# A change to a kernel

A Trainium2 kernel in raw Bass. Each change is traced through the code before it is run; then its result is given, and at the end why.

## The inputs

From the reference program:

~~~python
kernel_name = 'mk_macaron_d1_jaxref_r4_c71fda'
_drawn_inputs = setup_inputs
def setup_inputs(seed: int=0):
    np.random.seed(seed)
    _w = jnp.asarray
    def _L0_attn_setup():
        import jax, jax.numpy as jnp
        import numpy as np
        D_MODEL = 256
        key = jax.random.key(seed)
        kx, kq, kk, kv, ko = jax.random.split(key, 5)
        s = 1.0 / np.sqrt(D_MODEL)
        return {'x': jax.random.normal(kx, (4, 1024, D_MODEL), dtype=jnp.float32), 'W_q': jax.random.normal(kq, (D_MODEL, D_MODEL), dtype=jnp.float32) * s, 'W_k': jax.random.normal(kk, (D_MODEL, D_MODEL), dtype=jnp.float32) * s, 'W_v': jax.random.normal(kv, (D_MODEL, D_MODEL), dtype=jnp.float32) * s, 'W_o': jax.random.normal(ko, (D_MODEL, D_MODEL), dtype=jnp.float32) * s}
    _L0_attn_in = _L0_attn_setup()
    def _L0_ffn_setup():
        import jax, jax.numpy as jnp
        import numpy as np
        B, S, H, FF, E = (4, 1024, 256, 1024, 8)
        EPS = 1e-05
        key = jax.random.key(seed)
        ks = jax.random.split(key, 8)
        std = 0.02
        return {'x': jax.random.normal(ks[0], (B, S, H), jnp.float32), 'norm_weight': jnp.ones((H,), jnp.float32), 'router_w': jax.random.normal(ks[1], (E, H), jnp.float32) * std, 'router_b': jnp.zeros((E,), jnp.float32), 'fc1_w': jax.random.normal(ks[2], (E, FF, H), jnp.float32) * std, 'fc1_b': jnp.zeros((E, FF), jnp.float32), 'fc2_w': jax.random.normal(ks[3], (E, H, FF), jnp.float32) * std, 'fc2_b': jnp.zeros((E, H), jnp.float32)}
    _L0_ffn_in = _L0_ffn_setup()
    _d = {'L0_attn_x': _L0_attn_in['x'], 'L0_attn_W_q': _L0_attn_in['W_q'], 'L0_attn_W_k': _L0_attn_in['W_k'], 'L0_attn_W_v': _L0_attn_in['W_v'], 'L0_attn_W_o': _L0_attn_in['W_o'], 'L0_ffn_norm_weight': _L0_ffn_in['norm_weight'], 'L0_ffn_router_w': _L0_ffn_in['router_w'], 'L0_ffn_router_b': _L0_ffn_in['router_b'], 'L0_ffn_fc1_w': _L0_ffn_in['fc1_w'], 'L0_ffn_fc1_b': _L0_ffn_in['fc1_b'], 'L0_ffn_fc2_w': _L0_ffn_in['fc2_w'], 'L0_ffn_fc2_b': _L0_ffn_in['fc2_b']}
    _x0 = _d['L0_attn_x']
    _d['L0_attn_x'] = jax.random.normal(jax.random.fold_in(jax.random.key(seed), 1), (32, 512, 256), dtype=_x0.dtype)
    del _x0
    return _d
def setup_inputs(seed=0):
    import zlib
    import numpy as np
    out = dict(_drawn_inputs(seed))
    spreads = {'L0_ffn_norm_weight': (1.0, 0.2),
     'L0_ffn_router_b': (0.0, 0.525),
     'L0_ffn_fc1_b': (0.0, 0.276),
     'L0_ffn_fc2_b': (0.0, 0.1)}
    factors = {}
    for name, (base, spread) in spreads.items():
        noise = np.random.default_rng([zlib.crc32(name.encode()), seed]).standard_normal(out[name].shape)
        drawn = base * np.exp(spread * noise) if base else spread * noise
        out[name] = jnp.asarray(drawn.astype(out[name].dtype))
    for name, factor in factors.items():
        out[name] = (out[name] * factor).astype(out[name].dtype)
    return out
~~~

## The kernel

This version passes the check below. Parts that the changes do not touch are left out, as marked.

~~~python
from contextlib import ExitStack
import concourse.bass as bass
from concourse import mybir
from concourse.alu_op_type import AluOpType as ALU
F32 = mybir.dt.float32
F16 = mybir.dt.float16
BF16 = mybir.dt.bfloat16
I32 = mybir.dt.int32
U32 = mybir.dt.uint32
U8 = mybir.dt.uint8
ACT = mybir.ActivationFunctionType
AX = mybir.AxisListType
class Steps:
    def __init__(self, engine, sem):
        self.engine, self.sem, self.n = engine, sem, 0
    def done(self, instruction):
# ... lines 17 to 20 left out
    def link(self, instruction):
        self.done(instruction)
        self.sync()
def repeat(engine, steps, body, count, last=None, once=None):
# ... lines 25 to 37 left out
def wait(engine, sem, value):
    if not isinstance(value, int) or value > 0:
        engine.wait_ge(sem, value)
def macaron(nc, x, wq, wk, wv, wo_t, norm_w, router_t, router_b, fc1_t, fc1_b, fc2_t, fc2_b, out):
    P = 128
    B, S, D = x.shape
    T = B * S
# ... lines 45 to 47 left out
    KD = D // P
    KF = FF // P
    TG = S // P
    NG = T // S
    NC = CAP // S
# ... lines 53 to 58 left out
    SCORE = 1.0 / (D ** 0.5 * WS)
# ... lines 60 to 66 left out
    RING = 4
# ... lines 68 to 72 left out
    x1_d = nc.dram_tensor("x1_d", [T, D], F32).ap()
    z_d = nc.dram_tensor("z_d", [T, D], F32).ap()
    gate_d = nc.dram_tensor("gate_d", [NE * T, 1], F32).ap()
    def group(d, g):
        return d.rearrange("(g j p) d -> g p j d", p=P, j=TG)[g]
    ctx = ExitStack()
    with ctx:
        def sb(name, shape, dt, stack=ctx):
            return stack.enter_context(nc.sbuf_tensor(name, shape, dt))
        def sem(name):
            return ctx.enter_context(nc.semaphore(name))
# ... lines 84 to 87 left out
        ones_h = sb("ones_h", [P, P], F16)
        before = sb("before", [P, P], F32)
# ... lines 90 to 92 left out
        slot_row = sb("slot_row", [P, SLOTS * P], F16)
# ... lines 94 to 110 left out
        rw_h = sb("rw_h", [P, KD, NE], F16)
        rw_l = sb("rw_l", [P, KD, NE], F16)
        g_h = sb("g_h", [P, KD, D], F16)
        g_l = sb("g_l", [P, KD, D], F16)
        m_h = sb("m_h", [P, KD, D], F16)
        m_l = sb("m_l", [P, KD, D], F16)
        logits = sb("logits", [P, NT, NE], F32)
        mv = sb("mv", [P, RING, TG, 2], F32)
        bst = sb("bst", [P, RING, TG, 6], F32)
        nt = sb("nt", [P, 7, RING, TG], F32)
        zs = sb("zs", [P, RING, TG], F32)
        zb = sb("zb", [P, RING, TG], F32)
        ffn = ExitStack()
        w1_st = sb("w1_st", [P, KD, FF], F32, ffn)
        w2_st = sb("w2_st", [P, KF, D], F32, ffn)
        b2_st = sb("b2_st", [P, D], F32, ffn)
        w1_h = sb("w1_h", [P, 2, KD, FF], F16, ffn)
        w1_l = sb("w1_l", [P, 2, KD, FF], F16, ffn)
        w2_h = sb("w2_h", [P, 2, KF, D], F16, ffn)
        w2_l = sb("w2_l", [P, 2, KF, D], F16, ffn)
        b2_h = sb("b2_h", [P, D], F16, ffn)
        b2_l = sb("b2_l", [P, D], F16, ffn)
        b2_r = sb("b2_r", [P, 2, D], F16, ffn)
# ... lines 134 to 136 left out
        counts = sb("counts", [P, NE, P], F16, ffn)
        counts_now = sb("counts_now", [P, P], F16, ffn)
        first = sb("first", [P, NE, 1], F32, ffn)
        last_of = sb("last_of", [P, NE, 1], F32, ffn)
        tile_of = sb("tile_of", [P, SLOTS * P], F16, ffn)
        below = sb("below", [P, SLOTS * P], F16, ffn)
        seen = sb("seen", [P, NC, P], F16, ffn)
# ... lines 144 to 149 left out
        xe = sb("xe", [P, 2, TG, D], F32, shared)
        xt_h = sb("xt_h", [P, 2, KD, S], F16, shared)
        xt_l = sb("xt_l", [P, 2, KD, S], F16, shared)
        hf = sb("hf", [P, HF, S], F32, shared)
        hid_h = sb("hid_h", [P, 2, KF, S], F16, shared)
        hid_l = sb("hid_l", [P, 2, KF, S], F16, shared)
        ys = sb("ys", [P, 2, TG, D], F32, shared)
# ... lines 157 to 181 left out
        keys = [sb("key_1", [P, NE * P], F16, rout), sb("key_2", [P, NE * P], F16, rout)]
        byte = sb("byte", [P, 2, NE * P], F16, rout)
        thr_m = sb("thr_m", [P, P], F32, rout)
        rout.close()
        ffn.close()
        att = ExitStack()
        wst = sb("wst", [P, 4, KD, D], F32, att)
        xin = sb("xin", [P, WIDE, TG, D], F32, att)
        zz = sb("zz", [P, 2, TG, D], F32, att)
        zt_h = sb("zt_h", [P, 2, KD, S], F16, att)
        zt_l = sb("zt_l", [P, 2, KD, S], F16, att)
        u_h = sb("u_h", [P, KD, S], F16, att)
        u_l = sb("u_l", [P, KD, S], F16, att)
        v_h = sb("v_h", [P, TG, D], F16, att)
        v_l = sb("v_l", [P, TG, D], F16, att)
        pr = sb("pr", [P, TG, S], F32, att)
        pt_h = sb("pt_h", [P, 2, S], F16, att)
# ... lines 199 to 206 stand in the diff
        rinv = sb("rinv", [P, TG], F32, att)
        att.close()
        ps = [ctx.enter_context(nc.psum_tensor(f"ps{i}", [P, 2, 512], F32)) for i in range(4)]
        def bank(i):
            return ps[i // 2][:, i % 2, :]
        s_phase = sem("s_phase")
        s_pool, s_dve, s_act = sem("s_pool"), sem("s_dve"), sem("s_act")
        s_const, s_small, s_split = sem("s_const"), sem("s_small"), sem("s_split")
        s_wst = sem("s_wst")
        s_gm, s_gmh = sem("s_gm"), sem("s_gmh")
        s_in = [sem(f"s_in{i}") for i in range(WIDE)]
        s_mv, s_scale, s_z = sem("s_mv"), sem("s_scale"), sem("s_z")
        s_zst = [sem("s_zst0"), sem("s_zst1")]
        s_x2st = [sem("s_x2st0"), sem("s_x2st1")]
        s_tp, s_th, s_tl = sem("s_tp"), sem("s_th"), sem("s_tl")
        s_lg, s_lge = sem("s_lg"), sem("s_lge")
# ... lines 223 to 227 left out
        s_gate, s_gate_d = sem("s_gate"), sem("s_gate_d")
        s_weight = [sem(f"s_weight{c}") for c in range(NC)]
        s_bytes = sem("s_bytes")
        s_exp, s_pt, s_route, s_prr, s_cnt, s_tot = (sem(n) for n in ("s_exp", "s_pt", "s_route", "s_prr", "s_cnt", "s_tot"))
        s_w1d, s_w2d, s_b2d = sem("s_w1d"), sem("s_w2d"), sem("s_b2d")
        s_w1h, s_w1, s_w2h, s_w2 = sem("s_w1h"), sem("s_w1"), sem("s_w2h"), sem("s_w2")
        s_xe = [sem("s_xe0"), sem("s_xe1")]
        s_sc = [sem("s_sc0"), sem("s_sc1")]
        s_xt, s_xth, s_xtl = sem("s_xt"), sem("s_xth"), sem("s_xtl")
        s_h, s_gelu, s_hh, s_hl = sem("s_h"), sem("s_gelu"), sem("s_hh"), sem("s_hl")
        s_y, s_ys = sem("s_y"), sem("s_ys")
        s_tiles, s_pick, s_seen = sem("s_tiles"), sem("s_pick"), sem("s_seen")
        s_idx, s_b2 = sem("s_idx"), sem("s_b2")
        s_s, s_max, s_prob = sem("s_s"), sem("s_max"), sem("s_prob")
        s_ptp, s_pth, s_ptl = sem("s_ptp"), sem("s_pth"), sem("s_ptl")
# ... lines 243 to 249 stand in the diff
            return not isinstance(g, int) or 0 <= g < NG
        def turns(engine, turn, steps=None):
            for c in range(RING):
                n0 = steps.n if steps else 0
                turn(c, c)
            per = steps.n - n0 if steps else 0
            with engine.Fori(1, NG // RING) as i:
                for u in range(RING):
                    if steps:
                        steps.n = i * (RING * per) + (n0 + (u - RING + 1) * per)
                    turn(RING * i + u, u)
            if steps:
                steps.n = n0 + per * (NG - RING + 1)
            for c in range(NG, NG + RING):
                turn(c, c % RING)
        def flat(t):
            return t.rearrange("p a b -> p (a b)")
# ... lines 267 to 272 left out
        def _(sp):
            steps = Steps(sp, None)
            for dst, src in ((nw[:, :], norm_w), (rb[:, :], router_b.rearrange("(a e) -> a e", a=1).broadcast_to([P, NE])),
                             (b1[:, :, :], fc1_b),
                             (rw[:, :, :], router_t.rearrange("(k p) e -> p k e", p=P))):
                sp.dma_start(dst, src).then_inc(s_small, 16)
            def attention_weights():
                for dst, src in ((wst[:, 0], wq.rearrange("(k p) e -> p k e", p=P)),
# ... lines 281 to 283 left out
                    sp.dma_start(dst, src).then_inc(s_wst, 16)
            def scan_turns(i):
                for u in range(WIDE):
                    g = WIDE * i + u
                    wait(sp, s_z, g - WIDE + 1)
                    sp.dma_start(xin[:, u], group(xf, g)).then_inc(s_in[u], 16)
                    if on(g - LEAD):
                        z_out(g - LEAD, (u - LEAD) % 2)
            def z_out(g, v):
                sp.wait_ge(s_z, g + 1)
                sp.dma_start(group(z_d, g), zz[:, v]).then_inc(s_zst[v], 16)
            repeat(sp, steps, scan_turns, NG // WIDE, once=attention_weights)
            for g in range(NG - LEAD, NG):
                z_out(g, g % 2)
            sp.dma_start(x1_d.rearrange("(a b) d -> a (b d)", b=8), xf.rearrange("(a b) d -> a (b d)", b=8)).then_inc(s_copy, 16)
            for u in range(2):
                sp.wait_ge(s_zst[u], 16 * (NG // 2))
            stage_end(sp, 1)
            def ffn_loads(layer):
                for e in range(NE):
                    E = e + layer * NE
                    wait(sp, s_w1, KD * E)
                    sp.dma_start(w1_st[:, :, :], fc1_t[e].rearrange("(k p) f -> p k f", p=P)).then_inc(s_w1d, 16)
                    wait(sp, s_w2, 4 * E)
                    wait(sp, s_b2, E)
                    sp.dma_start(w2_st[:, :, :], fc2_t[e].rearrange("(k p) d -> p k d", p=P)).then_inc(s_w2d, 16)
                    sp.dma_start(b2_st[:, :], fc2_b[e].rearrange("(a d) -> a d", a=1).broadcast_to([P, D])).then_inc(s_b2d, 16)
                    if e == 0:
                        sp.wait_ge(s_gate, layer + 1)
# ... lines 313 to 330 stand in the diff
            stage_end(sp, 3)
            ffn_loads(1)
            stage_end(sp, 4)
        @block.gpsimd
        def _(pool):
            steps = Steps(pool, s_pool)
            pool.memset(ident[:, :], 0.0)
            pool.memset(ident_b[:, :], 0.0)
            pool.memset(causal[:, :], 0.0)
            pool.memset(ones[:, :], 1.0)
            pool.memset(ones_h[:, :], 1.0)
            pool.memset(before[:, :], 1.0)
            pool.memset(minus_half[:, :, :], -0.5)
            pool.memset(minus_one[:, :, :], -1.0)
            pool.memset(eps[:, :, :], EPS)
# ... lines 346 to 366 left out
            def row_factors(at, n):
                m, v = mv[:, at:at + n, :, 0], mv[:, at:at + n, :, 1]
                a, r, q, q2, c, r2, minus_m = (nt[:, k, at:at + n, :] for k in range(7))
                steps.done(pool.tensor_tensor(minus_m, m, minus_one[:, 0:n, :], ALU.mult))
# ... lines 371 to 378 left out
            def scan_turns(i):
                for w in range(WIDE // 2):
                    pool.wait_ge(s_mv, (WIDE // 2) * i + (w + 1))
                    wait(pool, s_z, WIDE * i + 2 * (w - 1))
                    row_factors(2 * w % RING, 2).then_inc(s_scale, 1)
            repeat(pool, steps, scan_turns, NG // WIDE)
# ... lines 385 to 427 left out
                gather(N0 + 1)
                gates(layer)
                pool.wait_ge(s_gate_d, 16 * (layer + 1))
                weights(N0)
                weights(N0 + 1)
                pool.wait_ge(s_copy, 16)
                for m in range(LAST + 1):
                    if m + 2 < LAST:
                        gather(N0 + m + 2)
                        weights(N0 + m + 2)
                    if m >= 1:
                        scatter(N0 + m - 1)
                for u in range(2):
                    pool.wait_ge(s_sc[u], 16 * TG * (NC // 2) * NE * (layer + 1))
            gate_sums(0)
# ... lines 443 to 453 stand in the diff
                    row_factors(1, 1).then_inc(s_scale2, 1)
            turns(pool, att_turn, steps)
            stage_end(pool, 3)
            gate_sums(1)
            ffn_rows(1, z_d, outf)
            stage_end(pool, 4)
        @block.scalar
        def _(act):
            steps = Steps(act, s_act)
            def copy(dst, src, **kw):
                return act.activation(dst, src, ACT.Copy, **kw)
            act.wait_ge(s_small, 16 * 4)
            steps.link(copy(nws[:, :], nw[:, :], scale=WS))
            for k in range(KD):
                steps.link(copy(rws[:, k, :], rw[:, k, :], scale=nws[:, k:k + 1]))
                steps.link(copy(rw_h[:, k, :], rws[:, k, :]))
            copy(nbias[:, 0:1], nws[:, 0:1]).then_inc(s_split, 1)
            def attention_weights():
                act.wait_ge(s_gm, 1)
                for n, dst in enumerate((g_h, m_h)):
                    for k in range(KD):
                        last = copy(dst[:, k, :], bank(4 + n)[:, k * D:(k + 1) * D], scale=WS)
                last.then_inc(s_gmh, 1)
            def th(g, u):
                for k in range(KD):
                    act.wait_ge(s_tp, KD * g + (k + 1))
                    if k == 0:
                        wait(act, s_lg, g - 1)
                    copy(zt_h[:, u, k, :], ps[u][:, k, :]).then_inc(s_th, 1)
            def normalise(dst, src, at):
                for t in range(TG):
                    last = act.activation(dst[:, t, :], src[:, t, :], ACT.Identity, bias=zb[:, at, t:t + 1], scale=zs[:, at, t:t + 1])
                return last
            def scan_turns(i):
                for w in range(WIDE // 2):
                    act.wait_ge(s_scale, (WIDE // 2) * i + (w + 1))
                    for v in range(2):
                        g = WIDE * i + (2 * w + v)
                        wait(act, s_tp, KD * (g - 1))
                        wait(act, s_zst[v], 8 * WIDE * i + 16 * w)
                        normalise(zz[:, v], xin[:, 2 * w + v], (2 * w + v) % RING).then_inc(s_z, 1)
                        if on(g - 1):
                            th(g - 1, (v - 1) % 2)
            repeat(act, steps, scan_turns, NG // WIDE, once=attention_weights)
            th(NG - 1, (NG - 1) % 2)
            stage_end(act, 1)
            def route(layer):
# ... lines 501 to 503 left out
                octets = flat(ps[1][:, :, :]).bitcast(U8).rearrange("p (n four) -> p n four", four=4)
                for k in range(2):
                    last = copy(byte[:, k, :], octets[:, :, 1 - k])
                last.then_inc(s_bytes, 1)
                act.wait_ge(s_pt, 2 * layer + 2)
                copy(flat(p_r[:, :, :]), flat(ps[0][:, :, :])).then_inc(s_prr, 1)
                act.wait_ge(s_above, layer + 1)
                for e in range(NE):
                    last = copy(above_out[:, e, :], above[:, e, :], accum_out=per_expert[:, ABOVE, e:e + 1])
                last.then_inc(s_nabove, 1)
            def ffn(layer):
                N0, E0 = layer * NC * NE, layer * NE
                LAST = NC * NE
                def xt_hi(n):
                    wait(act, s_h, KF * (n - 1))
                    for k in range(KD):
                        act.wait_ge(s_xt, KD * n + (k + 1))
                        copy(xt_h[:, n % 2, k, :], ps[0][:, k, :]).then_inc(s_xth, 1)
                def gelu(n, f):
# ... lines 523 to 530 left out
                    copy(hid_h[:, n % 2, f, :], hf[:, f % HF, :], scale=HS).then_inc(s_hh, 1)
                def w1_hi(E, k):
# ... lines 533 to 535 left out
                    copy(w1_h[:, E % 2, k, :], w1_st[:, k, :], scale=nws[:, k:k + 1]).then_inc(s_w1h, 1)
                def w2_hi(E, h):
# ... lines 538 to 541 left out
                    copy(w2_h[:, E % 2, part, :], w2_st[:, part, :], scale=WS).then_inc(s_w2h, 1)
                def y_out(n, t):
# ... lines 544 to 549 left out
                    copy(ys[:, n % 2, t, :], bank(4 + t % 2)[:, 0:D], scale=weight[:, E % 2, k:k + 1]).then_inc(s_ys, 1)
# ... lines 551 to 575 left out
            def hi_halves(ready, n, dst, done, b=4):
                for k in range(KD):
                    act.wait_ge(ready, KD * n + (k + 1))
                    copy(dst[:, k * S:(k + 1) * S], bank(b + k)).then_inc(done, 1)
            def pth(a, q):
                act.wait_ge(s_ptp, TG * a + (q + 1))
                wait(act, s_o, TG * a + (q - 1))
                copy(pt_h[:, q % 2, 0:P * (q + 1)], bank(6 + q % 2)[:, 0:P * (q + 1)]).then_inc(s_pth, 1)
            def att_turn(c, u):
                f, a, r = c - 1, c - 2, c - 3
                if on(a):
                    for q in range(TG):
                        act.wait_ge(s_max, TG * a + (q + 1))
                        wait(act, s_ptp, TG * (a - 1) + (q + 1))
                        if q == 0:
                            wait(act, s_x2, TG * (a - 1))
                        act.activation(pr[:, q, 0:P * (q + 1)], bank(q)[:, 0:P * (q + 1)], ACT.Exp,
                                       bias=nbias[:, q:q + 1], scale=SCORE, accum_out=rsum[:, u % 2, q:q + 1]).then_inc(s_prob, 1)
# ... lines 594 to 621 stand in the diff
            ffn(1)
            stage_end(act, 4)
        @block.vector
        def _(dve):
            steps = Steps(dve, s_dve)
            link = steps.link
            def bc_j(ap):
                return ap.unsqueeze(2).broadcast_to([P, NE, P])
            dve.wait_ge(s_const, 1)
            dve.wait_ge(s_split, 1)
            link(dve.tensor_scalar(apart[:, :], apart[:, :], NE - 1, None, ALU.bitwise_and))
            link(dve.tensor_scalar(same_expert[:, :], apart[:, :], 0.0, None, ALU.is_equal))
            for k in range(KD):
                link(dve.tensor_tensor(rw_l[:, k, :], rws[:, k, :], rw_h[:, k, :], ALU.subtract))
            def attention_weights():
                dve.wait_ge(s_gmh, 1)
                for n, (lo, hi) in enumerate(((g_l, g_h), (m_l, m_h))):
                    for k in range(KD):
                        dve.scalar_tensor_tensor(lo[:, k, :], bank(4 + n)[:, k * D:(k + 1) * D], WS, hi[:, k, :], ALU.mult, ALU.subtract)
            def stats(src, turn):
                for t in range(TG):
                    steps.done(dve.bn_stats(bst[:, turn, t, :], src[:, t, :]))
# ... lines 644 to 648 left out
            def tl(g, u):
                for k in range(KD):
                    dve.wait_ge(s_th, KD * g + (k + 1))
                    dve.tensor_tensor(zt_l[:, u, k, :], ps[u][:, k, :], zt_h[:, u, k, :], ALU.subtract).then_inc(s_tl, 1)
            def group_logits(g, b, earlier=0):
                dve.wait_ge(s_lg, g + (earlier + 1))
                dve.scalar_tensor_tensor(logits[:, bass.ds(g * TG, TG), :], bank(b)[:, 0:TG * NE].rearrange("p (t e) -> p t e", t=TG), 1.0 / WS,
                                         rb[:, :].unsqueeze(1).broadcast_to([P, TG, NE]), ALU.mult, ALU.add).then_inc(s_lge, 1)
            def scan_turns(i):
                for w in range(WIDE // 2):
                    g = WIDE * i + 2 * w
                    wait(dve, s_scale, (WIDE // 2) * i + (w - 1))
                    for v in range(2):
                        dve.wait_ge(s_in[2 * w + v], 16 * i + 16)
                        last = stats(xin[:, 2 * w + v], (2 * w + v) % RING)
# ... lines 664 to 669 left out
            repeat(dve, steps, scan_turns, NG // WIDE)
            attention_weights()
            for g in range(NG, NG + 6):
                group_logits(g - 6, 6 + g % 2)
                if g < NG + 4:
                    tl(g - 4, g % 2)
            stage_end(dve, 1)
            def route(layer):
# ... lines 678 to 681 left out
                dve.wait_ge(s_lge, NG * (layer + 1))
                link(dve.tensor_reduce(mx, by_tile, AX.X, ALU.max))
                dve.tensor_tensor(by_tile, by_tile, over_e(mx), ALU.subtract).then_inc(s_route, 1)
# ... lines 685 to 689 left out
                p_top = flat(ps[1][:, :, :]).bitcast(BF16).rearrange("p (n two) -> p n two", two=2)[:, :, 1]
# ... lines 691 to 694 left out
                for part in range(3):
# ... lines 696 to 698 left out
                    steps.done(dve.tensor_scalar(steps3[:, :], one_two_three[:, :], step, None, ALU.mult))
# ... lines 700 to 703 left out
                    for i in range(ROUNDS[part]):
# ... lines 705 to 709 left out
                        if i > 0:
                            steps.sync()
                            steps.done(dve.tensor_scalar(unit[:, :], unit[:, :], 0.25, None, ALU.mult))
# ... lines 713 to 720 left out
                        steps.done(dve.scalar_tensor_tensor(found_f[:, :], unit[:, 0:1], passed[:, :], found_f[:, :], ALU.mult, ALU.add))
# ... lines 722 to 743 left out
                link(dve.tensor_tensor_scan(flat(scan[:, :, :]), flat(equal[:, :, :]), flat(equal[:, :, :]), 0.0, ALU.add, ALU.bypass))
                link(dve.memset(prev[:, 0:1], 0.0))
                link(dve.tensor_copy(prev[:, 1:NE], scan[:, 0:NE - 1, P - 1]))
                dve.tensor_tensor(n_equal, scan[:, :, P - 1], prev, ALU.subtract).then_inc(s_aux, 1)
                wait_tr(layer, 1)
                link(dve.tensor_scalar(need, bank(5)[:, P:P + NE], -1.0, float(CAP), ALU.mult, ALU.add))
                link(dve.tensor_tensor(lim, need, bank(5)[:, P + NE:P + 2 * NE], ALU.subtract))
# ... lines 751 to 755 left out
                link(dve.tensor_tensor_scan(flat(scan[:, :, :]), flat(mask[:, :, :]), flat(mask[:, :, :]), 0.0, ALU.add, ALU.bypass))
                link(dve.tensor_copy(prev[:, 1:NE], scan[:, 0:NE - 1, P - 1]))
                dve.tensor_tensor(n_mask, scan[:, :, P - 1], prev, ALU.subtract).then_inc(s_aux, 1)
                wait_tr(layer, 2)
                steps.done(dve.tensor_copy(first[:, :, 0], bank(5)[:, P + 2 * NE:P + 3 * NE]))
                steps.done(dve.tensor_tensor(last_of[:, :, 0], bank(5)[:, P + 2 * NE:P + 3 * NE], n_mask, ALU.add))
                link(dve.tensor_tensor(base, bank(5)[:, P + 2 * NE:P + 3 * NE], prev, ALU.subtract))
# ... lines 763 to 771 left out
            def tiles(e, E):
                wait(dve, s_pick, NC * E)
                steps.done(dve.tensor_copy(counts_now[:, :], counts[:, e, :]))
                steps.done(dve.tensor_scalar(tile_of[:, :], slot_row[:, :], first[:, e, :], None, ALU.is_ge))
                link(dve.tensor_scalar(below[:, :], slot_row[:, :], last_of[:, e, :], None, ALU.is_lt))
                dve.tensor_tensor(tile_of[:, :], tile_of[:, :], below[:, :], ALU.mult).then_inc(s_tiles, 1)
            def count_slots(E, q):
                dve.wait_ge(s_pick, NC * E + q + 1)
                for j in range(SLOTS // NC):
                    k = q * (SLOTS // NC) + j
                    steps.done(dve.tensor_scalar(seen[:, j, 0:P - 1], bank(6)[:, j * P:j * P + P - 1], slot_id[:, k:k + 1], 0.0,
# ... lines 783 to 795 left out
            def ffn(layer):
                N0, E0 = layer * NC * NE, layer * NE
                LAST = NC * NE
                def xt_lo(n):
                    for k in range(KD):
                        dve.wait_ge(s_xth, KD * n + (k + 1))
                        dve.tensor_tensor(xt_l[:, n % 2, k, :], ps[0][:, k, :], xt_h[:, n % 2, k, :], ALU.subtract).then_inc(s_xtl, 1)
                def hidden_lo(n, f):
                    dve.wait_ge(s_hh, KF * n + f + 1)
                    dve.scalar_tensor_tensor(hid_l[:, n % 2, f, :], hf[:, f % HF, :], HS, hid_h[:, n % 2, f, :],
                                             ALU.mult, ALU.subtract).then_inc(s_hl, 1)
                def w1_lo(E, k):
                    dve.wait_ge(s_w1h, KD * E + k + 1)
                    dve.scalar_tensor_tensor(w1_l[:, E % 2, k, :], w1_st[:, k, :], nws[:, k:k + 1], w1_h[:, E % 2, k, :],
                                             ALU.mult, ALU.subtract).then_inc(s_w1, 1)
                def b2_rows(E):
# ... lines 812 to 814 left out
                    link(dve.scalar_tensor_tensor(b2_l[:, :], b2_st[:, :], YS, b2_h[:, :], ALU.mult, ALU.subtract))
                    link(dve.tensor_scalar(b2_h[:, :], b2_h[:, :], pick0[:, :], None, ALU.mult))
                    dve.scalar_tensor_tensor(b2_r[:, E % 2], b2_l[:, :], pick1[:, :], b2_h[:, :], ALU.mult, ALU.add).then_inc(s_b2, 1)
                def w2_lo(E, h):
                    dve.wait_ge(s_w2h, 4 * E + h + 1)
                    part = slice(h * KF // 4, (h + 1) * KF // 4)
                    dve.scalar_tensor_tensor(flat(w2_l[:, E % 2, part, :]), flat(w2_st[:, part, :]), WS, flat(w2_h[:, E % 2, part, :]),
                                             ALU.mult, ALU.subtract).then_inc(s_w2, 1)
# ... lines 823 to 858 left out
            def lo_halves(ready, n, dst, hi, done, b=4):
                for k in range(KD):
                    dve.wait_ge(ready, KD * n + (k + 1))
                    cols = slice(k * S, (k + 1) * S)
                    dve.tensor_tensor(dst[:, cols], bank(b + k), hi[:, cols], ALU.subtract).then_inc(done, 1)
            def ptl(a, q):
                dve.wait_ge(s_pth, TG * a + (q + 1))
                dve.tensor_tensor(pt_l[:, q % 2, 0:P * (q + 1)], bank(6 + q % 2)[:, 0:P * (q + 1)],
                                  pt_h[:, q % 2, 0:P * (q + 1)], ALU.subtract).then_inc(s_ptl, 1)
            def residual(a, q, v, ring):
                if q == 0:
                    wait(dve, s_z2, a - 1)
# ... lines 871 to 875 left out
                dve.scalar_tensor_tensor(x2[:, v, q, :], bank(q)[:, 0:D], rinv[:, q:q + 1], xin[:, ring, q, :],
                                         ALU.mult, ALU.add).then_inc(s_x2, 1)
            def att_turn(c, u):
                f, a, r, v, ring = c - 1, c - 2, c - 3, u % 2, (u - 2) % RING
                def biases(q):
                    dve.wait_ge(s_s, TG * a + (q + 1))
                    if q == 0:
                        wait(dve, s_prob, TG * a)
                    link(dve.tensor_reduce(nmax[:, q:q + 1], bank(q)[:, 0:P * (q + 1)], AX.X, ALU.max, negate=True))
                    dve.tensor_scalar(nbias[:, q:q + 1], nmax[:, q:q + 1], SCORE, None, ALU.mult).then_inc(s_max, 1)
                if on(a):
                    for q in range(TG):
                        biases(q)
                if on(r - 1):
                    group_logits(r - 1, 7, NG)
# ... lines 891 to 898 stand in the diff
                    residual(a, 1, v, ring)
                    ptl(a, 3)
                if on(c):
                    dve.wait_ge(s_in[u], 16 * (NG // WIDE) + ((c - u) * (16 // RING) + 16))
                    dve.wait_ge(s_scale, c + NG // 2)
# ... lines 904 to 911 stand in the diff
                if on(a):
                    dve.wait_ge(s_x2, TG * (a + 1))
                    wait(dve, s_scale2, a)
                    stats(x2[:, v], 1).then_inc(s_mv2, 1)
                if on(f):
                    lo_halves(s_vh, f, flat(v_l[:, :, :]), flat(v_h[:, :, :]), s_vl)
            turns(dve, att_turn, steps)
            stage_end(dve, 3)
            route(1)
            ffn(1)
            stage_end(dve, 4)
        @block.tensor
        def _(pe):
            def split3(dst, lhs, rhs, first=True, last=True):
                (lh, ll), (rh, rl) = lhs, rhs
                pe.matmul(dst, lh, rh, start=first, stop=False)
                pe.matmul(dst, lh, rl, start=False, stop=False)
                return pe.matmul(dst, ll, rh, start=False, stop=last)
            pe.wait_ge(s_const, 1)
            def attention_weights():
                pe.wait_ge(s_wst, 16 * 4)
                for a, c, b in ((0, 1, 4), (2, 3, 5)):
                    for m in range(KD):
                        for k in range(KD):
                            last = pe.matmul(bank(b)[:, m * D:(m + 1) * D], wst[:, a, k, m * P:(m + 1) * P], wst[:, c, k, :],
                                             start=(k == 0), stop=(k == KD - 1))
                last.then_inc(s_gm, 1)
            def transposes(dst, src, done, free):
                for k in range(KD):
                    free(k)
                    for t in range(TG):
                        last = pe.transpose(dst[:, k, t * P:(t + 1) * P], src[:, t, k * P:(k + 1) * P], ident[:, :])
                    last.then_inc(done, 1)
            def logit_products(b, hi, lo):
                for t in range(TG):
                    for k in range(KD):
                        for n, (a, w) in enumerate(((hi, rw_h), (hi, rw_l), (lo, rw_h))):
                            last = pe.matmul(bank(b)[:, t * NE:(t + 1) * NE], a[:, k, t * P:(t + 1) * P], w[:, k, :],
                                             start=(k == 0 and n == 0), stop=(k == KD - 1 and n == 2))
                return last
            pe.wait_ge(s_split, 1)
            def tz(g, v):
                pe.wait_ge(s_z, g + 1)
                transposes(ps[v], zz[:, v], s_tp, lambda k: wait(pe, s_tl, KD * (g - 2) + (k + 1)))
            def lg(g, v):
                pe.wait_ge(s_tl, KD * (g + 1))
                wait(pe, s_lge, g - 1)
                logit_products(6 + v, zt_h[:, v], zt_l[:, v]).then_inc(s_lg, 1)
            def scan_turns(i):
                for u in range(RING):
                    g = RING * i + u
# ... lines 963 to 967 left out
            with pe.Fori(1, NG // RING) as i:
                scan_turns(i)
            lg(NG - 1, (NG - 1) % 2)
            stage_end(pe, 1)
            def route(layer):
                pe.wait_ge(s_route, 3 * layer + 2)
                for b in range(NT // PER):
                    last = pe.transpose(ps[1][:, b // 4, (b % 4) * P:(b % 4 + 1) * P], logits[:, b * PER:(b + 1) * PER, :].rearrange("p t e -> p (t e)"), ident[:, :])
                last.then_inc(s_pt, 1)
                for e in range(NE):
                    last = pe.transpose(ps[0][:, e // 4, (e % 4) * P:(e % 4 + 1) * P], logits[:, :, e], ident[:, :])
# ... lines 979 to 990 left out
            def ffn(layer):
                N0, E0 = layer * NC * NE, layer * NE
                LAST = NC * NE
                def xt(n):
                    pe.wait_ge(s_xe[n % 2], 16 * TG * (n // 2 + 1))
                    transposes(ps[0], xe[:, n % 2], s_xt, lambda k: wait(pe, s_xtl, KD * (n - 1) + (k + 1)))
                def fc1(n, f):
# ... lines 998 to 1003 left out
                    for k in range(KD):
                        last = split3(bank(FC1[f % 3]), (w1_h[:, E % 2, k, f * P:(f + 1) * P], w1_l[:, E % 2, k, f * P:(f + 1) * P]),
                                      (xt_h[:, n % 2, k, :], xt_l[:, n % 2, k, :]), k == 0, k == KD - 1)
                    last.then_inc(s_h, 1)
                def fc2(n, t):
# ... lines 1009 to 1015 left out
                    dst = bank(4 + t % 2)[:, 0:D]
                    pe.matmul(dst, ones_h[:, :], b2_r[:, E % 2, :], start=True, stop=False)
                    for f in range(KF):
                        cols = slice(t * P, (t + 1) * P)
                        last = split3(dst, (hid_h[:, n % 2, f, cols], hid_l[:, n % 2, f, cols]), (w2_h[:, E % 2, f, :], w2_l[:, E % 2, f, :]),
# ... lines 1021 to 1034 left out
                    n = N0 + m
                    ahead, c = n // NC + 1, n % NC
                    for t in range(TG):
                        if m < LAST:
                            fc1(n, 2 * t)
                            fc1(n, 2 * t + 1)
                        if m >= 1:
                            fc2(n - 1, t)
                        if t == 0 and m + 1 < LAST:
                            xt(n + 1)
                        if ahead < E0 + NE and c < 2 and t % 2 == 0:
                            pick(ahead, 2 * c + t // 2)
            route(0)
            ffn(0)
            stage_end(pe, 2)
            def scores(a, v, q):
# ... lines 1051 to 1063 stand in the diff
                wait(pe, s_ptl, TG * a + (q - 1))
                if q == 1:
                    wait(pe, s_lge, a + (NG - 1))
                for k in range(q + 1):
                    last = pe.transpose(bank(6 + q % 2)[:, k * P:(k + 1) * P], pr[:, q, k * P:(k + 1) * P], ident[:, :])
                last.then_inc(s_ptp, 1)
            def values(a, q):
                pe.wait_ge(s_ptl, TG * a + q + 1)
                if q == 0:
                    pe.wait_ge(s_vl, KD * (a + 1))
                for k in range(q + 1):
                    cols = slice(k * P, (k + 1) * P)
                    last = split3(bank(q)[:, 0:D], (pt_h[:, q % 2, cols], pt_l[:, q % 2, cols]), (v_h[:, k, :], v_l[:, k, :]),
                                  k == 0, k == q)
                last.then_inc(s_o, 1)
            def att_turn(c, u):
                f, a, r = c - 1, c - 2, c - 3
                zf = (u - 1) % 2
                if on(a):
                    for q in range(TG):
# ... lines 1084 to 1098 stand in the diff
                    pt(a, 2)
# ... lines 1100 to 1116 stand in the diff
                if on(f):
                    for h in range(2):
                        pe.wait_ge(s_ul, KD * f + (h + 1))
# ... lines 1120 to 1126 stand in the diff
            stage_end(pe, 3)
            route(1)
            ffn(1)
            stage_end(pe, 4)
def kernel(L0_attn_x, L0_attn_W_q, L0_attn_W_k, L0_attn_W_v, L0_attn_W_o, L0_ffn_norm_weight, L0_ffn_router_w,
           L0_ffn_router_b, L0_ffn_fc1_w, L0_ffn_fc1_b, L0_ffn_fc2_w, L0_ffn_fc2_b):
    import numpy as np
    import concourse.bacc as bacc
    from concourse.bass_utils import run_bass_kernel_spmd
    def lay(a):
        return np.ascontiguousarray(a)
    experts, ff, _ = L0_ffn_fc1_w.shape
    arrays = {
        "x": lay(L0_attn_x),
        "wq": lay(L0_attn_W_q),
# ... lines 1142 to 1158 left out
~~~

## The check

Each version is built for the chip and then run in the instruction-level simulator with its race detector on. The run must end, and the outputs must be finite and agree with the reference within bounds. A version can fail by a data race, a semaphore race, a deadlock, NaN or inf, wrong values, a read of memory that it has not written, or a refusal by the build. The simulator fills memory that was never written with NaN and refuses most reads of bytes that still belong to an earlier tile.

## Change 1, to the kernel above

~~~diff
--- before.py
+++ after.py
@@ -199,8 +199,10 @@
         pt_l = sb("pt_l", [P, 2, S], F16, att)
         x2 = sb("x2", [P, 2, TG, D], F32, att)
         z2 = sb("z2", [P, 2, TG, D], F32, att)
-        z2t_h = sb("z2t_h", [P, KD, S], F16, att)
-        z2t_l = sb("z2t_l", [P, KD, S], F16, att)
+        zr = sb("zr", [P, TG, 2, D], F16, att)
+        zc = sb("zc", [P, 2, 2, KD, S], F16, att)
+        z2r = sb("z2r", [P, TG, 2, D], F16, att)
+        z2c = sb("z2c", [P, 2, KD, S], F16, att)
         nmax = sb("nmax", [P, TG], F32, att)
         nbias = sb("nbias", [P, TG], F32, att)
         rsum = sb("rsum", [P, 2, TG], F32, att)
@@ -243,7 +245,8 @@
         s_o, s_x2 = sem("s_o"), sem("s_x2")
         s_u, s_uh, s_ul = sem("s_u"), sem("s_uh"), sem("s_ul")
         s_v, s_vh, s_vl = sem("s_v"), sem("s_vh"), sem("s_vl")
-        s_z2t, s_z2h, s_z2l = sem("s_z2t"), sem("s_z2h"), sem("s_z2l")
+        s_zrh, s_zrl, s_zc = sem("s_zrh"), sem("s_zrl"), sem("s_zc")
+        s_z2h, s_z2l, s_z2c = sem("s_z2h"), sem("s_z2l"), sem("s_z2c")
         s_aux, s_trp = sem("s_aux"), sem("s_trp")
         s_mv2, s_scale2, s_z2 = sem("s_mv2"), sem("s_scale2"), sem("s_z2")
         def on(g):
@@ -313,18 +316,30 @@
                         sp.dma_start(gate_d.rearrange("(e t p) a -> t e (p a)", e=NE, p=P), gate[:, :, :]).then_inc(s_gate_d, 16)
             ffn_loads(0)
             stage_end(sp, 2)
+            def columns(dst, src, done):
+                for t in range(TG):
+                    sp.dma_start_transpose(dst[:, :, :, t * P:(t + 1) * P].rearrange("p h k s -> p (h k) s"),
+                                           src[:, t].rearrange("p h d -> p (h d)")).then_inc(done, 16)
             def att_turn(c, u):
+                f, r = c - 1, c - 3
                 if on(c):
                     wait(sp, s_x2, TG * (c - RING + 1))
                     sp.dma_start(xin[:, u], group(x1_d, c)).then_inc(s_in[u], 16)
+                if on(f):
+                    sp.wait_ge(s_zrl, f + 1)
+                    wait(sp, s_s, TG * (f - 1))
+                    columns(zc[:, (u - 1) % 2], zr, s_zc)
                 if on(c - 3):
                     v = (u - 3) % 2
                     sp.wait_ge(s_x2, TG * (c - 2))
                     sp.dma_start(group(outf, c - 3), x2[:, v]).then_inc(s_x2st[v], 16)
-                if on(c - 4):
-                    sp.wait_ge(s_z2, c - 3)
-                    sp.dma_start(group(z_d, c - 4), z2[:, u % 2]).then_inc(s_zst[u % 2], 16)
-            turns(sp, att_turn)
+                if on(r):
+                    sp.wait_ge(s_z2l, r + 1)
+                    wait(sp, s_lg, r + NG)
+                    columns(z2c, z2r, s_z2c)
+                    sp.dma_start(group(z_d, r), z2[:, (u - 3) % 2]).then_inc(s_zst[(u - 3) % 2], 16)
+            for c in range(NG + RING):
+                att_turn(c, c % RING)
             for u in range(2):
                 sp.wait_ge(s_x2st[u], 16 * (NG // 2))
                 sp.wait_ge(s_zst[u], 16 * NG)
@@ -443,11 +458,17 @@
             ffn_rows(0, z_d, x1_d)
             stage_end(pool, 2)
             def att_turn(c, u):
+                a, f, r = c - 2, c - 1, c - 3
+                if on(f):
+                    pool.wait_ge(s_zrh, f + 1)
+                    pool.tensor_tensor(zr[:, :, 1, :], zz[:, (u - 1) % 2], zr[:, :, 0, :], ALU.subtract).then_inc(s_zrl, 1)
                 if on(c):
                     pool.wait_ge(s_mv, c + (NG // 2 + 1))
                     pool.wait_ge(s_z, c + NG)
                     row_factors(0, 1).then_inc(s_scale, 1)
-                a = c - 2
+                if on(r):
+                    pool.wait_ge(s_z2h, r + 1)
+                    pool.tensor_tensor(z2r[:, :, 1, :], z2[:, (u - 3) % 2], z2r[:, :, 0, :], ALU.subtract).then_inc(s_z2l, 1)
                 if on(a):
                     pool.wait_ge(s_mv2, a + 1)
                     wait(pool, s_z2, a)
@@ -594,28 +615,28 @@
                 if on(a):
                     pth(a, 0)
                     pth(a, 1)
-                if on(f):
-                    wait(act, s_s, TG * (f - 1))
-                    hi_halves(s_tp, f + NG, flat(zt_h[:, (u - 1) % 2]), s_th)
                 if on(a):
                     pth(a, 2)
                     pth(a, 3)
                 if on(r):
                     v = (u - 3) % 2
                     act.wait_ge(s_scale2, r + 1)
-                    act.wait_ge(s_lg, r + (NG - 1))
                     wait(act, s_zst[v], 16 * (NG // 2) + 8 * (r - v))
                     normalise(z2[:, v], x2[:, v], 1).then_inc(s_z2, 1)
+                    act.wait_ge(s_z2, r + 1)
+                    wait(act, s_z2c, 16 * TG * r)
+                    copy(z2r[:, :, 0, :], z2[:, v]).then_inc(s_z2h, 1)
                 if on(f):
                     hi_halves(s_u, f, flat(u_h[:, :, :]), s_uh)
-                if on(r):
-                    hi_halves(s_z2t, r, flat(z2t_h[:, :, :]), s_z2h, 0)
                 if on(f):
                     hi_halves(s_v, f, flat(v_h[:, :, :]), s_vh)
                 if on(c):
                     act.wait_ge(s_scale, c + (NG // 2 + 1))
-                    wait(act, s_tp, KD * (c + (NG - 1)))
+                    wait(act, s_zrl, c - 1)
                     normalise(zz[:, u % 2], xin[:, u], 0).then_inc(s_z, 1)
+                    act.wait_ge(s_z, c + (NG + 1))
+                    wait(act, s_zc, 16 * TG * c)
+                    copy(zr[:, :, 0, :], zz[:, u % 2]).then_inc(s_zrh, 1)
             turns(act, att_turn)
             stage_end(act, 3)
             route(1)
@@ -891,8 +912,6 @@
                 if on(a):
                     ptl(a, 0)
                     ptl(a, 1)
-                if on(f):
-                    lo_halves(s_th, f + NG, flat(zt_l[:, (u - 1) % 2]), flat(zt_h[:, (u - 1) % 2]), s_tl)
                 if on(a):
                     residual(a, 0, v, ring)
                     ptl(a, 2)
@@ -904,8 +923,6 @@
                     stats(xin[:, u], 0).then_inc(s_mv, 1)
                 if on(f):
                     lo_halves(s_uh, f, flat(u_l[:, :, :]), flat(u_h[:, :, :]), s_ul)
-                if on(r):
-                    lo_halves(s_z2h, r, flat(z2t_l[:, :, :]), flat(z2t_h[:, :, :]), s_z2l, 0)
                 if on(a):
                     residual(a, 2, v, ring)
                     residual(a, 3, v, ring)
@@ -1051,13 +1068,11 @@
                 if q == 0:
                     pe.wait_ge(s_ul, KD * (a + 1))
                 wait(pe, s_x2, TG * (a - 1) + q + 1)
-                if q < KD:
-                    wait(pe, s_z2l, KD * (a - 2) + (q + 1))
                 dst = bank(q)[:, 0:P * (q + 1)]
                 for k in range(KD):
                     cols = slice(q * P, (q + 1) * P)
                     split3(dst, (u_h[:, k, cols], u_l[:, k, cols]),
-                           (zt_h[:, v, k, 0:P * (q + 1)], zt_l[:, v, k, 0:P * (q + 1)]), k == 0, False)
+                           (zc[:, v, 0, k, 0:P * (q + 1)], zc[:, v, 1, k, 0:P * (q + 1)]), k == 0, False)
                 pe.matmul(bank(q)[:, P * q:P * (q + 1)], ident_b[:, :], causal[:, :], start=False, stop=True).then_inc(s_s, 1)
             def pt(a, q):
                 pe.wait_ge(s_prob, TG * a + (q + 1))
@@ -1084,15 +1099,10 @@
                         scores(a, u % 2, q)
                 if on(r - 1):
                     wait(pe, s_ptl, TG * (a - 1) + TG if on(a - 1) else TG * NG)
-                    pe.wait_ge(s_z2l, KD * r)
-                    logit_products(7, z2t_h[:, :, :], z2t_l[:, :, :]).then_inc(s_lg, 1)
+                    pe.wait_ge(s_z2c, 16 * TG * r)
+                    logit_products(7, z2c[:, 0], z2c[:, 1]).then_inc(s_lg, 1)
                 if on(a):
                     pt(a, 0)
-                if on(f):
-                    def rear_read(k):
-                        wait(pe, s_vl, KD * (f - 1) + (k + 1))
-                    pe.wait_ge(s_z, f + (NG + 1))
-                    transposes(ps[2], zz[:, zf], s_tp, rear_read)
                 if on(a):
                     pt(a, 1)
                     values(a, 0)
@@ -1100,17 +1110,13 @@
                     values(a, 1)
                     pt(a, 3)
                 if on(f):
-                    pe.wait_ge(s_tl, KD * (f + (NG + 1)))
+                    pe.wait_ge(s_zc, 16 * TG * (f + 1))
                     for m in range(KD):
+                        wait(pe, s_vl, KD * (f - 1) + (m + 1))
                         for k in range(KD):
                             last = split3(ps[2][:, m, :], (g_h[:, k, m * P:(m + 1) * P], g_l[:, k, m * P:(m + 1) * P]),
-                                          (zt_h[:, zf, k, :], zt_l[:, zf, k, :]), k == 0, k == KD - 1)
+                                          (zc[:, zf, 0, k, :], zc[:, zf, 1, k, :]), k == 0, k == KD - 1)
                         last.then_inc(s_u, 1)
-                if on(r):
-                    def front_read(k):
-                        pe.wait_ge(s_x2, TG * a + (k + 1) if on(a) else TG * NG)
-                    pe.wait_ge(s_z2, r + 1)
-                    transposes(ps[0], z2[:, (u - 3) % 2], s_z2t, front_read)
                 if on(a):
                     values(a, 2)
                     values(a, 3)
@@ -1120,7 +1126,7 @@
                         for t in (2 * h, 2 * h + 1):
                             for k in range(KD):
                                 cols = slice(t * P, (t + 1) * P)
-                                last = split3(ps[2][:, h, (t % 2) * D:(t % 2 + 1) * D], (zt_h[:, zf, k, cols], zt_l[:, zf, k, cols]),
+                                last = split3(ps[2][:, h, (t % 2) * D:(t % 2 + 1) * D], (zc[:, zf, 0, k, cols], zc[:, zf, 1, k, cols]),
                                               (m_h[:, k, :], m_l[:, k, :]), k == 0, k == KD - 1)
                         last.then_inc(s_v, 1)
             turns(pe, att_turn)
~~~

### Trace

1. Hunks in order.
 - SBUF: z2t_h/z2t_l go; zr, zc, z2r, z2c (fp16) come.
 - Semaphores: s_z2t goes. s_zrh, s_zrl, s_zc, s_z2c are new, and s_z2h, s_z2l change meaning.
 - SP: adds `columns` (four DMA transposes, 16 each); the loop becomes 36 Python turns; the z_d store moves to r=c-3.
 - Pool: two subtracts fill the low halves of zr and z2r.
 - ScalarE: drops hi_halves for zt and z2t, drops the s_s and s_lg waits, adds two copies.
 - VectorE: drops two lo_halves.
 - PE scores: drops the s_z2l wait, reads zc.
 - PE turn: drops the transposes into ps[2] and ps[0]; logits wait on s_z2c; u waits on s_zc and s_vl; v reads zc.

2. Sizes. D=256, S=512, KD=2, TG=4, NG=32, RING=4. New bytes per partition: zr 4096, zc 8192, z2r 4096, z2c 4096, less 4096 removed: +16 KiB. The attention stack reuses the closed FFN stack's space. No space trouble appears.

3. Operand legality. `dst[:, :, :, t*P:(t+1)*P]` has h step 1024 and k step 512 with two k, so (h k) merges to four steps of 512. The source is 128 x 512 fp16. Column h*256+k*128+p goes to partition p, block (h,k), which is how scores and logits index it. The Trainium skill limits DMA transpose to 2-byte types, an SBUF destination and HWDGE issue; all hold. Both users are on SP, so there is one transposing stream. The Pool subtracts touch SBUF only.

4. Are zr writes and reads ordered? The ScalarE copy for c waits s_zc 64*c, so transposes 0..c-1 have landed. Pool for f waits s_zrh f+1. SP waits s_zrl f+1 before reading both halves. At c=0 the waits are nonpositive and skipped; c=5 needs 320, five groups of four DMAs. Group f+1's DMAs cannot be issued until group f's full count, so no partial count from two groups can meet a wait on s_zc. z2r follows the same chain with s_z2c 64*r.

5. zz reuse: normalise for c waits s_zrl c-1, covering Pool's read of group c-2; the ScalarE copy of c-2 precedes that Pool read. z2 reuse at r: ScalarE's turn r-1 waited s_z2c 64*(r-1), which implies Pool's subtract of r-2, and s_zst covers the store. Both are covered.

6. zc reuse: columns(f) waits s_s 4*(f-1), so scores of f-2 have finished, and PE completes matmuls in order, hence u and v of f-2 too. z2c reuse: s_lg r+32 means the logits of r-1 have finished. u in bank 4+m waits s_vl 2*(f-1)+m+1, half m of group f-1's v. Those names are written before they are read.

7. Deadlock? In turn c, Pool's f step needs ScalarE's end of turn c-1. SP columns(f) come before SP's r step. PE u needs only those columns. PE logits need SP's r step of turn c-1. ScalarE's r step needs s_scale2 from Pool's turn c-1. Every wait points to an earlier place; no cycle. The final s_zst target is 16 scan stores plus 16 attention stores per parity, times 16 = 512 = 16*NG.

8. Removed waits, bank 7. It holds logits (PE writes, VectorE group_logits reads) and odd-q transposes. Before `logit_products(7, ...)`, what proves VectorE has read the previous logits? No s_lge wait stands there. In a middle turn, say c=10, PE's pt(8,1) runs `wait(pe, s_lge, a + (NG - 1))` = 39, so group 6, written that same turn, was read before turn 11 writes group 7. While a is on, the question closes.

9. The last turns: a=c-2 is on through c=33. There pt(31,1) waits s_lge 62, so group 29 is read. At c=34, a=32 is off: PE writes group 30's logits to bank 7, s_lg becomes 63, and no pt follows. At c=35 PE waits `s_ptl` 128, reached in VectorE's turn 33, then `s_z2c` 2048, and writes group 31's logits to the same columns 0:32 of bank 7.

10. Does s_z2c 2048 imply that VectorE has read group 30? Its producer is SP columns(31) in turn 34, waiting s_z2l 32 (Pool) and s_lg 63 (PE), after the outf store's s_x2 128 (VectorE turn 33). Pool's 32nd subtract needs s_z2h 32. That copy needs s_scale2 32, from stats in VectorE's turn 33, plus s_zst and s_z2c 1984. group_logits(30) is VectorE's turn 34, incrementing only s_lge to 63. No wait in the chain names it or anything later on VectorE. It and SP are both merely released by s_lg 63.

11. The old code closed this: `pe.wait_ge(s_z2l, KD * r)` at c=35 needed 64, from lo_halves of group 31 in VectorE's turn 34, after group_logits(30) on that in-order queue. The change moved s_z2l to Pool and deleted that step. The transpose's latency (a fixed cost around 2 µs) will usually let VectorE finish first, but latency is not an order. The Trainium skill on PSUM asks for a semaphore guard per bank and quadrant between a PE write and a VectorE read.

12. Remaining bank places: scores wait s_x2 for banks 0-3, and the removed z2 transposes leave nothing else in ps[0]. v waits s_ul before reusing bank 4+h. stage_end bodies are left out, but they come after turn 35 and cannot order it.

13. Weighing: handshakes, layouts and values look sound, and the arithmetic split is unchanged. One fault stands: at turn 35 PE's logits for group 31 overwrite bank 7 without any order after VectorE's read of group 30. A detector that follows semaphore order should report it on any schedule; only one that judges by actual timing overlap would let it through. The forecast is a data race on PSUM bank 7.

Verdict before the run: it fails with a data race (chance of passing: 14 in 100).

### Result

The version failed with a data race.

~~~text
PsumBankConflict: PSUM bank conflict (core 0): PE WRITE(ps3) and the earlier DVE READ(ps3) both use PSUM bank 7, partitions 0-31, and nothing orders them: the earlier instruction is DVE instruction #2391 and engine PE is only synchronized with DVE instructions through #2390.
Prior Instruction I-11733 : DVE TensorScalarPtr wait:S[s_lg]>=63 out=[dt.float32@logits_set+960:[[1024, 128], [1, 32]]] in=[dt.float32@ps3_set+512:[[1024, 128], [1, 32]], 0.015625, dt.float32@rb_set:[[8, 128], [0, 4], [1, 8]]] op0=AluOpType.mult reverse0=False op1=AluOpType.add reverse1=False apply_transpose=False is_tensor_scalar_addr=False is_scalar_tensor_tensor=True is_tensor_tensor_scan=False negate_second_output=False  update:S[s_lge]++1
Current Instruction I-20657 :  PE Matmult wait:S[s_z2c]>=2048 out=[dt.float32@ps3_set+512:[[1024, 128], [1, 8]]] in=[dt.float16@rw_h_set:[[16, 128], [1, 8]], dt.float16@z2c_set:[[2048, 128], [1, 128]]] start_tensor_calc=True stop_tensor_calc=False tile_size=(128, 128) tile_position=(0, 0) 
~~~

## Trying a fix

Step 10 found this fault: I-20657 is PE's group 31 write behind `s_z2c` 2048; I-11733, DVE #2391, is the group 30 read behind `s_lg` 63. PE knows DVE only through #2390. The repair makes PE wait for `s_lge` 63 before writing.

~~~diff
--- before.py
+++ after.py
@@ -1101,4 +1101,5 @@
                     wait(pe, s_ptl, TG * (a - 1) + TG if on(a - 1) else TG * NG)
                     pe.wait_ge(s_z2c, 16 * TG * r)
+                    pe.wait_ge(s_lge, r + (NG - 1))
                     logit_products(7, z2c[:, 0], z2c[:, 1]).then_inc(s_lg, 1)
                 if on(a):
~~~

At turn 35, r is 32, so PE waits for `s_lge` 63, the increment of the group 30 read. VectorE makes it in turn 34 after PE's turn 34 product, so no cycle forms. In middle turns `pt` already demanded the same count one turn earlier; at turn 4 the count is 32, left by the scan. No space changes. The remaining risk is a hidden fault in the second feed-forward stage or in the final values. Chance of passing: 91 in 100.

The patched version passed the check.

The pass confirms that the wait for `s_lge` 63 closes the last-turn gap and leaves no other fault for the check to find; the patched version was not run on a chip. It cures the fault. Up to turn 34, `pt` has already demanded the same count a turn earlier, so it gives up only the freedom of turn 35's product to run before that read, and no part of the change. The printed code shows no second place to mend.

## Why change 1 failed

The original carried the order in `pe.wait_ge(s_z2l, KD * r)`: VectorE's `lo_halves` for the later group stood behind the earlier `group_logits` on its queue.

The rule, from the message and the Trainium skill's PSUM page: a PE write and a VectorE read of one bank and quadrant must be ordered by a semaphore. On a chip an overlap raises `PSUM_COLLISION` and spoils the read, so the hazard is real; the transposes' latency likely makes it rare (not run).

The trace in hindsight. Steps 9 to 11 decided it; their numbers recount correctly.

Step 5 misnames a place in "ScalarE's turn r-1 waited s_z2c 64*(r-1)": that wait stands in the step for group r-1, which is turn r+2; the cover it gives for z2 holds.

Step 7 is false in "PE u needs only those columns": u also waits on `s_vl`, from VectorE's earlier turn, which adds no cycle. Step 12 is false in "nothing else in ps[0]": besides `scores`, `values(a, 0)` and `values(a, 1)` write banks 0 and 1; the `s_x2` wait in `scores` covers them.

Step 2 rests on left-out lines: xe, hid and ys are in `shared`, whose relation to the FFN stack is not printed, and neither is the value of `WIDE`, which sizes `xin` in the attention set, so the sizes of the two sets cannot be compared. The patched version built and passed, so space and the transposes' legality are settled for the check.

To carry over. When work moves off an engine, check what its removed semaphore also implied about earlier reads on that engine's queue, especially in the drain turns, where a guard inside a conditional block no longer runs.
